# A change to a kernel

A Trainium2 kernel in Tile for eight cores. Each change is traced through the code before it is run; then its result is given, and at the end why.

## The inputs

From the reference program:

~~~python
kernel_name = 'mk_adj_resnorm_d4_adj_r2_ae16e1'
~~~

The reference program's inputs, by name, type and shape, before any split over the cores:

~~~text
x: bfloat16 [16, 512, 128]
adj: bfloat16 [512, 512]
L0_gnn_alpha_train: bfloat16 [512]
L0_gnn_w: bfloat16 [128, 128]
L0_gnn_d: bfloat16 [128]
L0_gnn_fc_in_w: bfloat16 [128, 128]
L0_gnn_fc_in_b: bfloat16 [128]
L1_gnn_W1: bfloat16 [256, 128]
L1_gnn_b1: bfloat16 [256]
L1_gnn_g1: bfloat16 [256]
L1_gnn_be1: bfloat16 [256]
L1_gnn_W2: bfloat16 [128, 256]
L1_gnn_b2: bfloat16 [128]
L1_gnn_g2: bfloat16 [128]
L1_gnn_be2: bfloat16 [128]
L2_gnn_W: bfloat16 [128, 384]
L3_gnn_W: bfloat16 [128, 128]
L3_gnn_a: bfloat16 [256, 1]
~~~

## The kernel

This version passes the check below.

~~~python
from math import comb
import concourse.bass as bass
from concourse import mybir
F32 = mybir.dt.float32
BF = mybir.dt.bfloat16
AF = mybir.ActivationFunctionType
ALU = mybir.AluOpType
AX = mybir.AxisListType
ET = mybir.EngineType
GROUPS = [list(range(8))]
DT = 0.125
EPS = 1e-5
def input_shard_spec():
    return {"x": (("core_a", "core_b", "hbm"), None, None)}
def kernel(tc, ins, outs):
    nc = tc.nc
    out = outs[0]
    x, adj = ins["x"], ins["adj"]
    V, S, P, T, D = nc.vector, nc.scalar, nc.gpsimd, nc.tensor, nc.sync
    with (
        tc.tile_pool(name="sb", bufs=1) as sb,
        tc.tile_pool(name="wk", bufs=2) as wk,
        tc.tile_pool(name="ps", bufs=1, space=bass.MemoryType.PSUM) as ps,
    ):
        ms = tc.manual_schedule(engines={ET.PE, ET.Activation, ET.DVE})
        ms.__enter__()
        def bank(tag, shape, dt=F32):
            return ps.tile(shape, dt, name="p" + tag, tag=tag)
        def blk(tile_, t, u):
            return tile_[:, t].rearrange("p (q u) -> p q u", u=4)[:, :, u]
        idf = sb.tile([128, 128], F32, name="idf")
        P.memset(idf[:], 0.0)
        P.affine_select(out=idf[:], in_=idf[:], compare_op=ALU.not_equal, fill=1.0, base=0,
                        pattern=[[-1, 128]], channel_multiplier=1)
        vv = sb.tile([128, 4, 128], BF, name="vv")
        bpad = sb.tile([128, 3, 128], BF, name="bpad")
        ctab = sb.tile([128, 8, 9], F32, name="ctab")
        va = sb.tile([128, 2, 4, 4, 33], BF, name="va")
        wh = sb.tile([128, 2, 4, 129], BF, name="wh")
        P.memset(ctab[:], 0.0)
        for k in range(8):
            for p in range(8 - k):
                P.memset(ctab[:, k, p:p + 1], DT * comb(k + p, k) + (1.0 if k == 0 and p == 0 else 0.0))
            P.memset(ctab[:, k, 8:9], float(comb(8, k)))
        hm = sb.tile([128, 4], BF, name="hm")
        P.memset(hm[:], 0.0)
        for h in range(4):
            P.memset(hm[32 * h:32 * h + 32, h:h + 1], 1.0)
        P.memset(vv[:], 0.0)
        P.memset(vv[:, :, 0:1], 1.0)
        P.memset(bpad[:], 0.0)
        P.memset(va[:, :, :, :, 32:33], 1.0)
        P.memset(wh[:, :, :, 128:129], 1.0)
        A_sb = sb.tile([128, 4, 512], BF, name="A_sb")
        x_sb = sb.tile([128, 2, 4, 128], BF, name="x_sb")
        w_sb = sb.tile([128, 128], BF, name="w_sb")
        fc_sb = sb.tile([128, 128], BF, name="fc_sb")
        al_sb = sb.tile([128, 4], BF, name="al_sb")
        d_sb = sb.tile([128, 1], F32, name="d_sb")
        d_bf = sb.tile([128, 1], BF, name="d_bf")
        fb_sb = sb.tile([128, 1], BF, name="fb_sb")
        W1_sb = sb.tile([128, 2, 128], BF, name="W1_sb")
        W2_sb = sb.tile([128, 256], BF, name="W2_sb")
        gb_bf = sb.tile([128, 6], BF, name="gb_bf")
        qkv_sb = sb.tile([128, 384], BF, name="qkv_sb")
        W3_sb = sb.tile([128, 128], BF, name="W3_sb")
        a3_sb = sb.tile([128, 2], BF, name="a3_sb")
        adjv = adj.rearrange("(p t) j -> p t j", t=4)
        D.dma_start(out=w_sb[:], in_=ins["L0_gnn_w"][:, :])
        S.dma_start(out=al_sb[:], in_=ins["L0_gnn_alpha_train"].rearrange("(p t) -> p t", t=4))
        S.dma_start(out=d_bf[:], in_=ins["L0_gnn_d"].rearrange("(p o) -> p o", o=1))
        D.dma_start(out=A_sb[:, 0:2], in_=adjv[:, 0:2])
        S.dma_start(out=A_sb[:, 2:4], in_=adjv[:, 2:4])
        D.dma_start(out=fc_sb[:], in_=ins["L0_gnn_fc_in_w"][:, :])
        D.dma_start(out=x_sb[:], in_=x.rearrange("b (p t) d -> p b t d", t=4))
        D.dma_start(out=fb_sb[:], in_=ins["L0_gnn_fc_in_b"].rearrange("(p o) -> p o", o=1))
        D.dma_start(out=W1_sb[:], in_=ins["L1_gnn_W1"].rearrange("(f p) d -> p f d", p=128))
        D.dma_start(out=W2_sb[:], in_=ins["L1_gnn_W2"][:, :])
        D.dma_start(out=W3_sb[:], in_=ins["L3_gnn_W"][:, :])
        D.dma_start(out=qkv_sb[:], in_=ins["L2_gnn_W"][:, :])
        D.dma_start(out=gb_bf[:, 0:2], in_=ins["L1_gnn_g1"].rearrange("(f p) -> p f", p=128))
        D.dma_start(out=gb_bf[:, 2:4], in_=ins["L1_gnn_be1"].rearrange("(f p) -> p f", p=128))
        D.dma_start(out=gb_bf[:, 4:5], in_=ins["L1_gnn_g2"].rearrange("(p o) -> p o", o=1))
        D.dma_start(out=gb_bf[:, 5:6], in_=ins["L1_gnn_be2"].rearrange("(p o) -> p o", o=1))
        D.dma_start(out=a3_sb[:], in_=ins["L3_gnn_a"].rearrange("(c p) o -> p (c o)", p=128))
        S.preload_act_table_set("natural_log_exp_and_others")
        def gather(dst, src, pattern="R p f -> S p R f"):
            with tc.collective(replica_groups=GROUPS, shared_outs=[dst], sems=1) as cc:
                inc = cc.remote_dma_broadcast_einops(dst, src, remote_sem=cc.sems[0], repeat=pattern)
                cc.wait_inc(cc.sems[0], inc, acquire=[dst])
        def mm(o, lhsT, rhs, start, stop):
            T.matmul(o, lhsT=lhsT, rhs=rhs, start=start, stop=stop, skip_group_check=True)
        def warm(dst, n, cols=512):
            for _ in range(n):
                T.matmul(dst[:, 0:cols], lhsT=zw[:, 0:128], rhs=zw[:, 0:cols], start=True, stop=True)
        def gather(dst, src, pattern="R p f -> S p R f"):
            with tc.collective(replica_groups=GROUPS, shared_outs=[dst], sems=1) as cc:
                inc = cc.remote_dma_broadcast_einops(dst, src, remote_sem=cc.sems[0], repeat=pattern)
                cc.wait_inc(cc.sems[0], inc, acquire=[dst])
        def mm(o, lhsT, rhs, start, stop):
            T.matmul(o, lhsT=lhsT, rhs=rhs, start=start, stop=stop, skip_group_check=True)
        def warm(dst, n, cols=512):
            for _ in range(n):
                T.matmul(dst[:, 0:cols], lhsT=zw[:, 0:128], rhs=zw[:, 0:cols], start=True, stop=True)
        pid = nc.vector.partition_id()
        zw = sb.tile([128, 512], BF, name="zw")
        V.memset(zw[:], 0.0)
        pwc = bank("A2", [128, 2, 512])
        warm(pwc[:, 0], 6)
        ones = sb.tile([128, 128], BF, name="ones")
        V.memset(ones[:], 1.0)
        eps = sb.tile([128, 1], F32, name="eps")
        V.memset(eps[:], EPS)
        idb = sb.tile([128, 128], BF, name="idb")
        V.tensor_copy(out=idb[:], in_=idf[:])
        F = sb.tile([128, 7, 128], F32, name="F")
        Rb = sb.tile([128, 9, 128], BF, name="Rb")
        cen = Rb[:, 8]
        V.tensor_scalar(out=F[:, 0], in0=idf[:], scalar1=-1.0 / 128, scalar2=None, op0=ALU.add)
        V.tensor_copy(out=cen, in_=F[:, 0])
        i875 = sb.tile([128, 128], F32, name="i875")
        V.tensor_scalar(out=i875[:], in0=idf[:], scalar1=1.0 - DT, scalar2=None, op0=ALU.mult)
        s_c = sb.tile([128, 4], F32, name="s_c")
        ns_c = sb.tile([128, 4], F32, name="ns_c")
        S.activation(out=s_c[:], in_=al_sb[:], func=AF.Exp, scale=-1.0)
        V.tensor_scalar(out=s_c[:], in0=s_c[:], scalar1=1.0, scalar2=2.0 / DT, op0=ALU.add, op1=ALU.mult)
        V.reciprocal(out=s_c[:], in_=s_c[:])
        V.tensor_scalar(out=ns_c[:], in0=s_c[:], scalar1=-1.0, scalar2=None, op0=ALU.mult)
        V.tensor_scalar(out=d_sb[:], in0=d_bf[:], scalar1=0.0, scalar2=1.0, op0=ALU.max, op1=ALU.min)
        wT = sb.tile([128, 128], F32, name="wT")
        wdT = sb.tile([128, 128], F32, name="wdT")
        pw = bank("s0", [128, 128], BF)
        T.transpose(pw[:], w_sb[:], idb[:])
        warm(pwc[:, 0], 2)
        V.tensor_copy(out=wT[:], in_=pw[:])
        V.tensor_scalar(out=wdT[:], in0=pw[:], scalar1=d_sb[:], scalar2=DT, op0=ALU.mult, op1=ALU.mult)
        W1f = sb.tile([128, 128], F32, name="W1f")
        mm(pwc[:, 1, 0:128], wT[:], wdT[:], True, False)
        mm(pwc[:, 1, 0:128], idf[:], i875[:], False, True)
        M_sb = sb.tile([128, 4, 512], BF, name="M_sb")
        MT = sb.tile([128, 4, 512], BF, name="MT")
        AT = sb.tile([128, 4, 512], BF, name="AT")
        pat = bank("A1", [128, 4, 4, 128], BF)
        pm0 = bank("A0", [128, 2, 4, 256], BF)
        pmt = [bank("s0", [128, 4, 128], BF)[:], bank("s1", [128, 4, 128], BF)[:], pm0[:, 0, :, 0:128], pm0[:, 1, :, 0:128]]
        def mscale(t, eng):
            if eng == "v":
                V.tensor_scalar(out=M_sb[:, t], in0=A_sb[:, t], scalar1=s_c[:, t:t + 1], scalar2=None, op0=ALU.mult)
            else:
                S.activation(out=M_sb[:, t], in_=A_sb[:, t], func=AF.Copy, scale=s_c[:, t:t + 1])
        def mdiag(t):
            dg = blk(M_sb, t, t)
            V.scalar_tensor_tensor(out=dg, in0=idb[:], scalar=ns_c[:, t:t + 1], in1=dg, op0=ALU.mult, op1=ALU.add)
        def atr(t):
            for mt in range(4):
                T.transpose(pat[:, t, mt], blk(A_sb, t, mt), idb[:])
        def mtr(t):
            for mt in range(4):
                T.transpose(pmt[t][:, mt], blk(M_sb, t, mt), idb[:])
        def mtev(t, eng):
            eng(out=MT[:, :, t * 128:(t + 1) * 128], in_=pmt[t])
        mscale(3, "s")
        S.copy(out=W1f[:], in_=pwc[:, 1, 0:128])
        for t in range(3):
            mscale(t, "v")
            mdiag(t)
        mdiag(3)
        atr(0)
        mtr(0)
        atr(1)
        mm(pwc[:, 0, 0:128], W1f[:], F[:, 0], True, False)
        mm(pwc[:, 0, 128:256], W1f[:], W1f[:], False, True)
        mtr(1)
        atr(2)
        mtr(2)
        atr(3)
        mtr(3)
        mtev(0, S.copy)
        mtev(1, S.copy)
        S.copy(out=F[:, 1:3], in_=pwc[:, 0, 0:256].rearrange("p (a b) -> p a b", a=2))
        mtev(2, V.tensor_copy)
        mtev(3, V.tensor_copy)
        mtb = sb.tile([128, 4, 64], BF, name="mtb")
        V.tensor_copy(out=mtb[:], in_=MT[:, :, bass.ds(pid * 64, 64)])
        mm(pwc[:, 1, 0:384], F[:, 2], F[:, 0:3], True, True)
        S.copy(out=F[:, 3:6], in_=pwc[:, 1, 0:384].rearrange("p (a b) -> p a b", a=3))
        ck = sb.tile([128, 9], F32, name="ck")
        V.tensor_copy(out=ck[:], in_=ctab[:, bass.ds(pid, 1), :].rearrange("p a c -> p (a c)"))
        cidk = sb.tile([128, 8, 128], BF, name="cidk")
        for p in range(8):
            V.tensor_scalar(out=cidk[:, p], in0=idb[:], scalar1=ck[:, p:p + 1], scalar2=None, op0=ALU.mult)
        c2 = sb.tile([128, 4, 64], BF, name="c2")
        c3 = sb.tile([128, 4, 64], BF, name="c3")
        c2all = sb.tile([128, 8, 256], BF, name="c2all")
        c3all = sb.tile([128, 4, 8, 64], BF, name="c3all")
        xT = sb.tile([128, 2, 4, 128], BF, name="xT")
        def mpow(src, dst, tag):
            pc = bank(tag, [128, 4, 64])
            for mt in range(4):
                for kt in range(4):
                    mm(pc[:, mt], blk(M_sb, kt, mt), src[:, kt], kt == 0, kt == 3)
            V.tensor_copy(out=dst[:], in_=pc[:])
        mpow(mtb, c2, "s0")
        gather(c2all[:], c2[:].rearrange("p a b -> p (a b)"))
        px = bank("s1", [128, 2, 4, 128], BF)
        for b in range(2):
            for t in range(4):
                T.transpose(px[:, b, t], x_sb[:, b, t], idb[:])
        V.tensor_copy(out=xT[:], in_=px[:])
        mm(pwc[:, 0, 0:256], F[:, 5], F[:, 0:2], True, False)
        mm(pwc[:, 0, 256:512], F[:, 5], F[:, 3:5], False, True)
        S.copy(out=F[:, 6], in_=pwc[:, 0, 0:128])
        for p, sl in ((1, 1), (2, 3), (3, 4)):
            V.tensor_copy(out=Rb[:, 8 - p], in_=F[:, sl])
        mpow(c2, c3, "s1")
        gather(c3all[:], c3[:], "R p m c -> S p m R c")
        M2T = c2all[:].rearrange("p r (m c) -> p r m c", m=4)
        M3T = c3all[:].rearrange("p m r c -> p m (r c)")
        mm(pwc[:, 1, 0:128], F[:, 5], F[:, 6], True, True)
        for q in range(4):
            (S.copy if q % 2 else V.tensor_copy)(out=Rb[:, 4 - q], in_=pwc[:, 0, q * 128:(q + 1) * 128])
        V.tensor_copy(out=Rb[:, 0], in_=pwc[:, 1, 0:128])
        fck = sb.tile([128, 128], BF, name="fck")
        fbk = sb.tile([128, 1], BF, name="fbk")
        rsel = sb.tile([128, 128], BF, name="rsel")
        V.tensor_scalar(out=fck[:], in0=fc_sb[:], scalar1=ck[:, 8:9], scalar2=None, op0=ALU.mult)
        V.tensor_scalar(out=fbk[:], in0=fb_sb[:], scalar1=ck[:, 8:9], scalar2=None, op0=ALU.mult)
        V.tensor_copy(out=rsel[:], in_=Rb[:, bass.ds(pid, 1), :].rearrange("p a c -> p (a c)"))
        MxT = sb.tile([128, 2, 4, 128], BF, name="MxT")
        M2xT = sb.tile([128, 2, 4, 128], BF, name="M2xT")
        def mx(b):
            pm = bank("s%d" % b, [128, 512])
            for mt in range(4):
                mm(pm[:], x_sb[:, b, mt], MT[:, mt], mt == 0, mt == 3)
            S.copy(out=MxT[:, b].rearrange("p a b -> p (a b)"), in_=pm[:])
        mx(0)
        pg = bank("A0", [128, 2, 512])
        for p in range(8):
            mm(pg[:, 0, 0:128], cidk[:, p], Rb[:, 8 - p], p == 0, False)
        mm(pg[:, 0, 0:128], fck[:], rsel[:], False, False)
        mm(pg[:, 0, 128:129], rsel[:], fbk[:], False, True)
        mm(pg[:, 1, 0:128], fc_sb[:], cen, True, False)
        mm(pg[:, 1, 128:129], cen, fb_sb[:], False, True)
        gk = sb.tile([128, 130], BF, name="gk")
        g8 = sb.tile([128, 130], BF, name="g8")
        gall = sb.tile([128, 8, 130], BF, name="gall")
        V.tensor_copy(out=gk[:, 0:129], in_=pg[:, 0, 0:129])
        V.memset(gk[:, 129:130], 0.0)
        gather(gall[:], gk[:])
        V.tensor_copy(out=g8[:, 0:129], in_=pg[:, 1, 0:129])
        mx(1)
        for t in range(4):
            S.copy(out=AT[:, :, t * 128:(t + 1) * 128], in_=pat[:, t])
        rsum = sb.tile([128, 4], F32, name="rsum")
        dgs = sb.tile([128, 4], F32, name="dgs")
        junk = sb.tile([128, 4, 128], F32, name="junk")
        for t in range(4):
            V.tensor_reduce(out=rsum[:, t:t + 1], in_=A_sb[:, t], axis=AX.X, op=ALU.add)
            P.tensor_tensor(out=junk[:, t], in0=blk(A_sb, t, t), in1=idf[:], op=ALU.mult)
        V.scalar_tensor_tensor(out=vv[:, :, 1], in0=rsum[:], scalar=-1.0, in1=s_c[:], op0=ALU.add, op1=ALU.mult)
        for b in range(2):
            pm = bank("s%d" % b, [128, 512])
            for mt in range(4):
                mm(pm[:], x_sb[:, b, mt], M2T[:, :, mt], mt == 0, mt == 3)
            if b:
                V.tensor_copy(out=M2xT[:, b].rearrange("p a b -> p (a b)"), in_=pm[:])
            else:
                S.copy(out=M2xT[:, b].rearrange("p a b -> p (a b)"), in_=pm[:])
        pv_ = bank("A0", [128, 2, 512])
        for t in range(4):
            for mt in range(4):
                mm(pv_[:, 0, t:t + 1], MT[:, mt, t * 128:(t + 1) * 128], vv[:, mt, 1:2], mt == 0, mt == 3)
        for mt in range(4):
            for kt in range(4):
                mm(pv_[:, 1, mt:mt + 1], blk(A_sb, kt, mt), ones[:, 0:1], kt == 0, kt == 3)
        V.tensor_copy(out=vv[:, :, 2], in_=pv_[:, 0, 0:4])
        V.tensor_reduce(out=dgs[:], in_=junk[:], axis=AX.X, op=ALU.add)
        V.tensor_tensor(out=dgs[:], in0=rsum[:], in1=dgs[:], op=ALU.subtract)
        dinv = sb.tile([128, 4], F32, name="dinv")
        V.tensor_tensor(out=dinv[:], in0=pv_[:, 1, 0:4], in1=dgs[:], op=ALU.add)
        S.activation(out=dinv[:], in_=dinv[:], func=AF.Ln, bias=1.0)
        S.activation(out=dinv[:], in_=dinv[:], func=AF.Exp, scale=-0.5)
        vT = sb.tile([128, 4, 128], BF, name="vT")
        beta = sb.tile([128, 3, 128], BF, name="beta")
        for i in range(2):
            V.tensor_copy(out=bpad[:, i, 0:3], in_=gall[:, 3 * i:3 * i + 3, 128])
        V.tensor_copy(out=bpad[:, 2, 0:2], in_=gall[:, 6:8, 128])
        V.tensor_copy(out=bpad[:, 2, 2:3], in_=g8[:, 128:129])
        pvt = bank("s0", [128, 7, 128], BF)
        for t in range(4):
            T.transpose(pvt[:, t], vv[:, t], idb[:])
        pqs = {}
        def qpart(i, r, lt, first=False, last=False):
            k = 3 * i + r
            g = g8[:, 0:128] if k == 8 else gall[:, k, 0:128]
            for t in range(4):
                for b in range(2):
                    mm(pqs[i][:, t, b], lt[:, b, t], g, first and b == 0 and t % 2 == 0,
                       last and b == 1 and t % 2 == 1)
        def qbias(i):
            for t in range(4):
                mm(pqs[i][:, t], vT[:, t], beta[:, i].unsqueeze(1).to_broadcast([128, 2, 128]), False, False)
        def m3y(i, Y):
            for t in range(4):
                for mt in range(4):
                    mm(pqs[i][:, t], M3T[:, mt, t * 128:(t + 1) * 128], Y[:, mt], False, mt == 3 and t % 2 == 1)
        def yev(i):
            Y = wk.tile([128, 4, 2, 128], BF, name="Y", tag="Y")
            V.tensor_copy(out=Y[:, 0:2], in_=pqs[i][:, 0:2])
            S.copy(out=Y[:, 2:4], in_=pqs[i][:, 2:4])
            return Y
        pqs[2] = bank("A2", [128, 4, 2, 128])
        qpart(2, 2, M2xT, first=True)
        for i in range(3):
            T.transpose(pvt[:, 4 + i], bpad[:, i], idb[:])
        V.tensor_copy(out=vT[:], in_=pvt[:, 0:4])
        S.copy(out=beta[:], in_=pvt[:, 4:7])
        qpart(2, 0, xT)
        qpart(2, 1, MxT)
        for t in range(4):
            mm(pqs[2][:, t], vT[:, t], beta[:, 2].unsqueeze(1).to_broadcast([128, 2, 128]), False, t % 2 == 1)
        Y = yev(2)
        pqs[1] = bank("A1", [128, 4, 2, 128])
        qpart(1, 0, xT, first=True)
        qpart(1, 1, MxT)
        qbias(1)
        qpart(1, 2, M2xT)
        mkT = sb.tile([128, 4, 512], BF, name="mkT")
        dgd = sb.tile([128, 4, 128], BF, name="dgd")
        for t in range(4):
            V.tensor_scalar(out=dgd[:, t], in0=idb[:], scalar1=dinv[:, t:t + 1], scalar2=None, op0=ALU.mult)
        pdb = bank("s1", [128, 512])
        mm(pdb[:], ones[:], dgd[:], True, True)
        dbc = sb.tile([128, 512], BF, name="dbc")
        S.copy(out=dbc[:], in_=pdb[:])
        m3y(1, Y)
        AhT = sb.tile([128, 4, 512], BF, name="AhT")
        def ahat(mt):
            V.tensor_scalar(out=mkT[:, mt], in0=AT[:, mt], scalar1=0.0, scalar2=None, op0=ALU.not_equal)
            dg = AT[:, mt, mt * 128:(mt + 1) * 128]
            V.tensor_tensor(out=dg, in0=dg, in1=idb[:], op=ALU.add)
            V.scalar_tensor_tensor(out=AhT[:, mt], in0=AT[:, mt], scalar=dinv[:, mt:mt + 1], in1=dbc[:], op0=ALU.mult, op1=ALU.mult)
        ahat(0)
        Y = yev(1)
        pqs[0] = bank("A0", [128, 4, 2, 128])
        qpart(0, 1, MxT, first=True)
        qpart(0, 2, M2xT)
        qpart(0, 0, xT)
        qbias(0)
        for mt in range(1, 4):
            ahat(mt)
        m3y(0, Y)
        z0 = pqs[0]
        nmk = sb.tile([128, 4, 512], BF, name="nmk")
        for mt in range(4):
            P.tensor_scalar(out=nmk[:, mt], in0=mkT[:, mt], scalar1=-1.0, scalar2=1e33, op0=ALU.add, op1=ALU.mult)
        W1T = sb.tile([128, 2, 128], BF, name="W1T")
        W2T = sb.tile([128, 2, 128], BF, name="W2T")
        W3T = sb.tile([128, 128], BF, name="W3T")
        pt = bank("s0", [128, 7, 128], BF)
        for f in range(2):
            T.transpose(pt[:, f], W1_sb[:, f], idb[:])
            T.transpose(pt[:, 2 + f], W2_sb[:, f * 128:(f + 1) * 128], idb[:])
        T.transpose(pt[:, 4], W3_sb[:], idb[:])
        for i in range(2):
            T.transpose(pt[:, 5 + i], qkv_sb[:, i * 128:(i + 1) * 128], idb[:])
        pdum = bank("A1", [128, 512])
        warm(pdum, 12)
        def stats_v(z, rs):
            n = len(z)
            st = wk.tile([128, n, 6], F32, name="lst", tag="lst%d" % n)
            mv = wk.tile([128, n, 2], F32, name="lmv", tag="lmv%d" % n)
            for t in range(n):
                V.bn_stats(out=st[:, t], in_=z[t])
            for t in range(n):
                V.bn_aggr(out=mv[:, t], in_=st[:, t])
            return mv
        def rstd(rs, var, scale=1.0):
            S.activation(out=rs, in_=var, func=AF.Ln, bias=eps[:], scale=scale)
            S.activation(out=rs, in_=rs, func=AF.Exp, scale=-0.5)
        def stats_s(z):
            n = len(z)
            sq = wk.tile([128, n], F32, name="lsq", tag="lsq%d" % n)
            jk = wk.tile([128, n, 128], BF, name="ljk", tag="ljk%d" % n)
            for t in range(n):
                S.activation(out=jk[:, t], in_=z[t], func=AF.Square, accum_out=sq[:, t:t + 1])
            return sq
        x1 = sb.tile([128, 2, 4, 128], BF, name="x1")
        rsA = wk.tile([128, 4], F32, name="rsA", tag="rsA")
        rsB = wk.tile([128, 4], F32, name="rsB", tag="rsB")
        mvA = stats_v([z0[:, t, b] for t in (0, 1) for b in (0, 1)], rsA)
        sqB = stats_s([z0[:, t, b] for t in (2, 3) for b in (0, 1)])
        rstd(rsA[:], mvA[:, :, 1])
        rstd(rsB[:], sqB[:], 1.0 / 128)
        for rs_, t0 in ((rsA, 0), (rsB, 2)):
            V.tensor_tensor(out=x1[:, :, t0:t0 + 2].rearrange("p b t d -> p t b d"), in0=z0[:, t0:t0 + 2],
                            in1=rs_[:].rearrange("p (t b) -> p t b", b=2).unsqueeze(3).to_broadcast([128, 2, 2, 128]), op=ALU.mult)
        S.copy(out=W1T[:], in_=pt[:, 0:2])
        S.copy(out=W2T[:], in_=pt[:, 2:4])
        S.copy(out=W3T[:], in_=pt[:, 4])
        qkT = sb.tile([128, 2, 128], BF, name="qkT")
        S.copy(out=qkT[:], in_=pt[:, 5:7])
        mh = sb.tile([128, 4, 128], BF, name="mh")
        qz = sb.tile([128, 4, 128], BF, name="qz")
        P.tensor_tensor(out=qz[:], in0=qkT[:, 0].unsqueeze(1).to_broadcast([128, 4, 128]), in1=hm[:].unsqueeze(2).to_broadcast([128, 4, 128]), op=ALU.mult)
        gb = sb.tile([128, 6], F32, name="gb")
        aggT = sb.tile([128, 2, 512], BF, name="aggT")
        hps = [bank("A%d" % (f + 1), [128, 2, 512]) for f in range(2)]
        st1 = sb.tile([128, 2, 2, 6], F32, name="st1")
        def agg(b):
            pm = bank("s%d" % b, [128, 512])
            for mt in range(4):
                mm(pm[:], x1[:, b, mt], AhT[:, mt], mt == 0, mt == 3)
            S.copy(out=aggT[:, b], in_=pm[:])
        def hid(b):
            for f in range(2):
                mm(hps[f][:, b], W1T[:, f], aggT[:, b], True, True)
                V.bn_stats(out=st1[:, f, b], in_=hps[f][:, b])
        agg(0)
        agg(1)
        hid(0)
        hid(1)
        st1a = sb.tile([128, 8, 24], F32, name="st1a")
        gather(st1a[:], st1[:].rearrange("p a b c -> p (a b c)"))
        W3e = sb.tile([128, 129], BF, name="W3e")
        wa1 = sb.tile([128, 128], BF, name="wa1")
        pwa = bank("s1", [128, 132])
        mm(pwa[:, 0:128], W3T[:], cen, True, False)
        mm(pwa[:, 128:130], W3T[:], a3_sb[:], False, True)
        V.tensor_copy(out=W3e[:, 0:128], in_=pwa[:, 0:128])
        V.tensor_copy(out=W3e[:, 128:129], in_=pwa[:, 129:130])
        V.tensor_copy(out=wa1[:], in_=pwa[:, 128:129].to_broadcast([128, 128]))
        V.tensor_copy(out=gb[:], in_=gb_bf[:])
        pmh = bank("s0", [128, 4, 128])
        for h in range(4):
            mm(pmh[:, h], qz[:, h], qkT[:, 1], h == 0, h == 3)
        S.copy(out=mh[:], in_=pmh[:])
        pdum = bank("s1", [128, 512])
        warm(pdum, 10)
        mv1 = sb.tile([128, 2, 2], F32, name="mv1")
        st1c = sb.tile([128, 2, 8, 12], F32, name="st1c")
        V.tensor_copy(out=st1c[:].rearrange("p f r c -> p r f c"), in_=st1a[:].rearrange("p r (f c) -> p r f c", f=2))
        for f in range(2):
            V.bn_aggr(out=mv1[:, f], in_=st1c[:, f].rearrange("p r c -> p (r c)"))
        rs1 = sb.tile([128, 2], F32, name="rs1")
        sc1 = sb.tile([128, 2], F32, name="sc1")
        nsh1 = sb.tile([128, 2], F32, name="nsh1")
        sh1 = sb.tile([128, 1], F32, name="sh1")
        rstd(rs1[:], mv1[:, :, 1])
        V.tensor_tensor(out=sc1[:], in0=rs1[:], in1=gb[:, 0:2], op=ALU.mult)
        V.tensor_tensor(out=nsh1[:], in0=sc1[:], in1=mv1[:, :, 0], op=ALU.mult)
        V.tensor_tensor(out=sh1[:], in0=gb[:, 2:3], in1=nsh1[:, 0:1], op=ALU.subtract)
        V.tensor_tensor(out=nsh1[:, 1:2], in0=nsh1[:, 1:2], in1=gb[:, 3:4], op=ALU.subtract)
        h_sb = sb.tile([128, 2, 2, 512], BF, name="h_sb")
        po = bank("A0", [128, 2, 512])
        st2 = sb.tile([128, 2, 6], F32, name="st2")
        oT = sb.tile([128, 2, 512], BF, name="oT")
        for b in range(2):
            S.activation(out=h_sb[:, 0, b], in_=hps[0][:, b], func=AF.Relu, scale=sc1[:, 0:1], bias=sh1[:])
            V.tensor_scalar(out=h_sb[:, 1, b], in0=hps[1][:, b], scalar1=sc1[:, 1:2], scalar2=nsh1[:, 1:2], op0=ALU.mult, op1=ALU.max)
        warm(pdum, 4)
        for b in range(2):
            for f in range(2):
                mm(po[:, b], W2T[:, f], h_sb[:, f, b], f == 0, f == 1)
        for b in range(2):
            V.bn_stats(out=st2[:, b], in_=po[:, b])
            S.copy(out=oT[:, b], in_=po[:, b])
        st2a = sb.tile([128, 8, 12], F32, name="st2a")
        gather(st2a[:], st2[:].rearrange("p a b -> p (a b)"))
        pz = bank("A2", [128, 2, 2, 2, 128])
        for h in range(2):
            for b in range(2):
                mm(pz[:, h, b], idb[:], x1[:, b, 2 * h:2 * h + 2], b == 0, False)
        warm(pdum, 8)
        mv2 = sb.tile([128, 2], F32, name="mv2")
        V.bn_aggr(out=mv2[:], in_=st2a[:].rearrange("p r c -> p (r c)"))
        rs2 = sb.tile([128, 1], F32, name="rs2")
        sc2 = sb.tile([128, 1], F32, name="sc2")
        sh2 = sb.tile([128, 1], F32, name="sh2")
        rstd(rs2[:], mv2[:, 1:2])
        csc = sb.tile([128, 128], BF, name="csc")
        csh = sb.tile([128, 128], BF, name="csh")
        V.tensor_tensor(out=sc2[:], in0=rs2[:], in1=gb[:, 4:5], op=ALU.mult)
        V.tensor_scalar(out=csc[:], in0=cen, scalar1=sc2[:], scalar2=None, op0=ALU.mult)
        V.tensor_tensor(out=sh2[:], in0=sc2[:], in1=mv2[:, 0:1], op=ALU.mult)
        V.tensor_tensor(out=sh2[:], in0=gb[:, 5:6], in1=sh2[:], op=ALU.subtract)
        V.tensor_scalar(out=csh[:], in0=cen, scalar1=sh2[:], scalar2=None, op0=ALU.mult)
        x2 = sb.tile([128, 2, 4, 128], BF, name="x2")
        for b in range(2):
            for h in range(2):
                for t in range(2):
                    mm(pz[:, h, b, t], oT[:, b, (2 * h + t) * 128:(2 * h + t + 1) * 128], csc[:], False, False)
        for h in range(2):
            mm(pz[:, h], ones[:], csh[:].unsqueeze(1).unsqueeze(1).to_broadcast([128, 2, 2, 128]), False, True)
        x2T = sb.tile([128, 2, 4, 128], BF, name="x2T")
        yT = sb.tile([128, 2, 4, 512], BF, name="yT")
        z2 = sb.tile([128, 2, 4, 128], F32, name="z2")
        x3 = sb.tile([128, 2, 4, 128], BF, name="x3")
        x3T = sb.tile([128, 2, 4, 128], BF, name="x3T")
        z3 = sb.tile([128, 2, 4, 128], F32, name="z3")
        x4 = sb.tile([128, 2, 4, 128], BF, name="x4")
        outv = out.rearrange("(r b) (p t) d -> b p r t d", b=2, t=4)
        rs_l = sb.tile([128, 2, 2, 2], F32, name="rs_l")
        pdum = bank("s1", [128, 512])
        warm(pdum, 12)
        for b in range(2):
            mvA = stats_v([pz[:, 0, b, t] for t in range(2)], None)
            sqB = stats_s([pz[:, 1, b, t] for t in range(2)])
            S.activation(out=rs_l[:, 1, b], in_=sqB[:], func=AF.Ln, bias=eps[:], scale=1.0 / 128)
            S.activation(out=rs_l[:, 0, b], in_=mvA[:, :, 1], func=AF.Ln, bias=eps[:])
            S.activation(out=rs_l[:, :, b], in_=rs_l[:, :, b], func=AF.Exp, scale=-0.5)
        def x2_apply(b):
            V.tensor_tensor(out=x2[:, b].rearrange("p (h t) d -> p h t d", h=2), in0=pz[:, :, b],
                            in1=rs_l[:, :, b].unsqueeze(3).to_broadcast([128, 2, 2, 128]), op=ALU.mult)
        px2, pys, pvv = {}, {}, {}
        def x2_tr(b, tag):
            px2[b] = bank(tag, [128, 4, 128], BF)
            for t in range(4):
                T.transpose(px2[b][:, t], x2[:, b, t], idb[:])
        def x2_ev(b):
            V.tensor_copy(out=x2T[:, b], in_=px2[b][:])
        def y_mm(b, hs, tag):
            pm = bank(tag, [128, len(hs), 512])
            for i, h in enumerate(hs):
                mm(pm[:, i], mh[:, h], x2T[:, b], True, True)
                pys[(b, h)] = pm[:, i]
        def y_ev(b, h, eng):
            (S.copy if eng == "s" else V.tensor_copy)(out=yT[:, b, h], in_=pys[(b, h)])
        def v_mm(b, tag):
            pm = pvv[b] = bank(tag, [128, 4, 128])
            for t in range(4):
                mm(pm[:, t], x2T[:, b, t], qkv_sb[:, 256:384], t == 0, t == 3)
        def v_ev(b):
            V.tensor_copy(out=va[:, b, :, :, 0:32], in_=pvv[b][:].rearrange("p t (h e) -> p t h e", h=4))
        chunks = [(b, ih, hp, jp) for b in range(2) for ih in range(2) for hp in range(2) for jp in range(2)]
        MSPLIT = (0, 1, 3, 7, 14)
        pscs, pvs, pexs, PTs = {}, {}, {}, {}
        def scores(n):
            b, ih, hp, jp = chunks[n]
            psc = pscs[n] = bank("A%d" % (n % 2), [128, 2, 2, 256])
            mm(psc[:, 0], idb[:], nmk[:, 2 * jp:2 * jp + 2, ih * 256:(ih + 1) * 256], True, False)
            for j in range(2):
                for h in range(2):
                    mm(psc[:, h, j], x2T[:, b, 2 * jp + j], yT[:, b, 2 * hp + h, ih * 256:(ih + 1) * 256], h == 1 and j == 0, j == 1)
        def exps(n):
            pexs[n] = wk.tile([128, 2, 2, 256], BF, name="pex", tag="pex", bufs=5)
            S.activation(out=pexs[n][:], in_=pscs[n][:], func=AF.Exp, scale=float(1.0 / 32 ** 0.5))
        def masks(n):
            b, ih, hp, jp = chunks[n]
            PTs[n] = pexs[n]
            m = mkT[:, 2 * jp:2 * jp + 2, ih * 256:(ih + 1) * 256]
            if n in MSPLIT:
                for j, e in enumerate((V, P)):
                    e.tensor_tensor(out=pexs[n][:, 1, j], in0=pexs[n][:, 1, j], in1=m[:, j], op=ALU.mult)
            else:
                (V if n == 15 else P).tensor_tensor(out=pexs[n][:, 1], in0=pexs[n][:, 1], in1=m, op=ALU.mult)
        def pv_mm(n):
            b, ih, hp, jp = chunks[n]
            if hp == 0 and jp == 0:
                pvs[(b, ih)] = bank("s%d" % ih, [128, 2, 4, 33])
            pv = pvs[(b, ih)]
            for j in range(2):
                for t in range(2):
                    for h in range(2):
                        mm(pv[:, t, 2 * hp + h], PTs[n][:, h, j, t * 128:(t + 1) * 128], va[:, b, 2 * jp + j, 2 * hp + h],
                           hp == 0 and jp == 0 and j == 0 and t == 0 and h == 0, hp == 1 and jp == 1 and j == 1 and t == 1 and h == 1)
        mv2s = {}
        def z2_fin(b, ih):
            pv = pvs[(b, ih)]
            rec = wk.tile([128, 2, 4, 1], F32, name="rec", tag="rec")
            V.reciprocal(out=rec[:], in_=pv[:, :, :, 32:33])
            zs = z2[:, b, 2 * ih:2 * ih + 2]
            V.tensor_tensor(out=zs.rearrange("p t (h e) -> p t h e", h=4), in0=pv[:, :, :, 0:32], in1=rec[:].to_broadcast([128, 2, 4, 32]), op=ALU.mult)
            V.tensor_tensor(out=zs, in0=zs, in1=x2[:, b, 2 * ih:2 * ih + 2], op=ALU.add)
        def z2_stats(b, ih):
            mv2s[(b, ih)] = stats_v([z2[:, b, 2 * ih + t] for t in range(2)], None)
        rs2s = {}
        def z2_rstd(b, ih):
            rs2s[(b, ih)] = wk.tile([128, 2], F32, name="rs2_", tag="rs2_")
            rstd(rs2s[(b, ih)][:], mv2s[(b, ih)][:, :, 1])
        def x3_apply(b, ih):
            mv, rs_ = mv2s[(b, ih)], rs2s[(b, ih)]
            for t in range(2):
                V.tensor_scalar(out=x3[:, b, 2 * ih + t], in0=z2[:, b, 2 * ih + t], scalar1=mv[:, t, 0:1], scalar2=rs_[:, t:t + 1],
                                op0=ALU.subtract, op1=ALU.mult)
        r1 = [sb.tile([128, 512], BF, name="r1_%d" % b) for b in range(2)]
        e2 = sb.tile([128, 2, 4], F32, name="e2")
        f2 = sb.tile([128, 2, 4], F32, name="f2")
        pus, ps1s, pws = {}, {}, {}
        px3 = {}
        def x3_tr(b, ih, tag):
            px3[(b, ih)] = bank(tag, [128, 2, 128], BF)
            for t in range(2):
                T.transpose(px3[(b, ih)][:, t], x3[:, b, 2 * ih + t], idb[:])
        def x3_ev(b, ih):
            V.tensor_copy(out=x3T[:, b, 2 * ih:2 * ih + 2], in_=px3[(b, ih)][:])
        def l3_mm(b, ih, tag):
            pm = bank(tag, [128, 2, 512])
            ps1s[(b, ih)] = pm[:, 0, 0:256]
            pws[(b, ih)] = pm[:, 1, 0:258].rearrange("p (t c) -> p t c", t=2)
            mm(ps1s[(b, ih)], wa1[:], x3T[:, b, 2 * ih:2 * ih + 2], True, True)
            for t in range(2):
                mm(pws[(b, ih)][:, t], x3T[:, b, 2 * ih + t], W3e[:], t == 0, t == 1)
        def l3_r1(b, ih):
            S.activation(out=r1[b][:, ih * 256:(ih + 1) * 256], in_=ps1s[(b, ih)], func=AF.Exp, scale=0.8)
        def l3_ef(b, ih):
            S.activation(out=e2[:, b, 2 * ih:2 * ih + 2], in_=pws[(b, ih)][:, :, 128], func=AF.Exp)
            S.activation(out=f2[:, b, 2 * ih:2 * ih + 2], in_=pws[(b, ih)][:, :, 128], func=AF.Exp, scale=0.2)
        def l3_whev(b, ih, eng):
            (S.copy if eng == "s" else V.tensor_copy)(out=wh[:, b, 2 * ih:2 * ih + 2, 0:128], in_=pws[(b, ih)][:, :, 0:128])
        started = set()
        gms = {}
        def l3_gmv(b, jt, c0, c1, eng=V):
            gt = wk.tile([128, 512], BF, name="gt", tag="gt", bufs=4)
            gm = gms[(b, jt, c0)] = sb.tile([128, 512], BF, name="gm%d%d%d" % (b, jt, c0))
            V.tensor_scalar(out=gt[:, c0:c1], in0=r1[b][:, c0:c1], scalar1=e2[:, b, jt:jt + 1], scalar2=f2[:, b, jt:jt + 1], op0=ALU.mult, op1=ALU.max)
            eng.tensor_tensor(out=gm[:, c0:c1], in0=gt[:, c0:c1], in1=mkT[:, jt, c0:c1], op=ALU.mult)
        def l3_gmp(b, jt, c0, c1):
            gm = gms[(b, jt, c0)]
            if b not in pus:
                pus[b] = bank("A0" if b else "A2", [128, 4, 256])
            for t in range(c0 // 128, c1 // 128):
                first = (b, t // 2) not in started
                started.add((b, t // 2))
                mm(pus[b][:, t, 0:129], gm[:, t * 128:(t + 1) * 128], wh[:, b, jt], first, jt == 3 and t % 2 == 1)
        def l3_gm(b, jt, c0, c1, eng=V):
            l3_gmv(b, jt, c0, c1, eng)
            l3_gmp(b, jt, c0, c1)
        sq3 = {}
        rs3 = {}
        def l3_z(b, ih):
            pu = pus[b]
            rec = wk.tile([128, 2, 1], F32, name="rec3", tag="rec3")
            V.reciprocal(out=rec[:], in_=pu[:, 2 * ih:2 * ih + 2, 128:129])
            for t in range(2):
                V.scalar_tensor_tensor(out=z3[:, b, 2 * ih + t], in0=pu[:, 2 * ih + t, 0:128], scalar=rec[:, t], in1=x3[:, b, 2 * ih + t], op0=ALU.mult, op1=ALU.add)
        def l3_rstd(b, ih):
            rs3[(b, ih)] = wk.tile([128, 2], F32, name="rs3_", tag="rs3_")
            sq = stats_s([z3[:, b, 2 * ih + t] for t in range(2)])
            rstd(rs3[(b, ih)][:], sq[:], 1.0 / 128)
        def l3_out(b, ih):
            s_ = slice(2 * ih, 2 * ih + 2)
            V.tensor_tensor(out=x4[:, b, s_], in0=z3[:, b, s_], in1=rs3[(b, ih)][:].unsqueeze(2).to_broadcast([128, 2, 128]), op=ALU.mult)
            allx = sb.tile([128, 8, 256], BF, name="allx%d%d" % (b, ih))
            gather(allx[:], x4[:, b, s_].rearrange("p a b -> p (a b)"))
            av = allx[:].rearrange("p r (t d) -> p r t d", t=2)
            D.dma_start(out=outv[b, :, 0:4, s_], in_=av[:, 0:4])
            D.dma_start(out=outv[b, :, 4:8, s_], in_=av[:, 4:8])
        def l3_x4s(b, ih):
            for t in range(2):
                S.activation(out=x4[:, b, 2 * ih + t], in_=z3[:, b, 2 * ih + t], func=AF.Copy, scale=rs3[(b, ih)][:, t:t + 1])
        def l3_x4(b, ih):
            s_ = slice(2 * ih, 2 * ih + 2)
            V.tensor_tensor(out=x4[:, b, s_], in0=z3[:, b, s_], in1=rs3[(b, ih)][:].unsqueeze(2).to_broadcast([128, 2, 128]), op=ALU.mult)
        def l3_send(b):
            dst = [sb.tile([128, 8, 256], BF, name="allx%d%d" % (b, ih)) for ih in range(2)]
            with tc.collective(replica_groups=GROUPS, shared_outs=[t[:] for t in dst], sems=2) as cc:
                incs = [cc.remote_dma_broadcast_einops(dst[ih][:], x4[:, b, 2 * ih:2 * ih + 2].rearrange("p a b -> p (a b)"),
                                                       remote_sem=cc.sems[ih], repeat="R p f -> S p R f") for ih in range(2)]
                for ih in range(2):
                    cc.wait_inc(cc.sems[ih], incs[ih], acquire=[dst[ih][:]])
            for ih in range(2):
                av = dst[ih][:].rearrange("p r (t d) -> p r t d", t=2)
                D.dma_start(out=outv[b, :, 0:4, 2 * ih:2 * ih + 2], in_=av[:, 0:4])
                (S if b else D).dma_start(out=outv[b, :, 4:8, 2 * ih:2 * ih + 2], in_=av[:, 4:8])
        x2_apply(0)
        x2_tr(0, "s1")
        x2_ev(0)
        x2_apply(1)
        y_mm(0, [0], "s0")
        y_mm(0, [1], "s1")
        y_ev(0, 0, "s")
        y_ev(0, 1, "v")
        scores(0)
        scores(1)
        y_mm(0, [2, 3], "A2")
        v_mm(0, "s1")
        x2_tr(1, "s0")
        def gm_pair(b, j0, j1, c0, c1):
            gts = []
            for jt in (j0, j1):
                gt = wk.tile([128, 512], BF, name="gt", tag="gt", bufs=4)
                V.tensor_scalar(out=gt[:, c0:c1], in0=r1[b][:, c0:c1], scalar1=e2[:, b, jt:jt + 1], scalar2=f2[:, b, jt:jt + 1], op0=ALU.mult, op1=ALU.max)
                gts.append(gt)
            for jt, gt in zip((j0, j1), gts):
                gm = gms[(b, jt, c0)] = sb.tile([128, 512], BF, name="gm%d%d%d" % (b, jt, c0))
                V.tensor_tensor(out=gm[:, c0:c1], in0=gt[:, c0:c1], in1=mkT[:, jt, c0:c1], op=ALU.mult)
        fa = {
            0: lambda: y_ev(0, 2, "s"),
            3: lambda: y_ev(1, 0, "s"),
            6: lambda: (z2_rstd(0, 0), y_ev(1, 2, "s")),
            10: lambda: (z2_rstd(0, 1), l3_r1(0, 0), l3_ef(0, 0)),
        }
        fv = {
            0: lambda: (y_ev(0, 3, "v"), v_ev(0)),
            1: lambda: x2_ev(1),
            3: lambda: y_ev(1, 1, "v"),
            5: lambda: (z2_fin(0, 0), z2_stats(0, 0)),
            6: lambda: y_ev(1, 3, "v"),
            7: lambda: x3_apply(0, 0),
            8: lambda: v_ev(1),
            9: lambda: (z2_fin(0, 1), x3_ev(0, 0), z2_stats(0, 1)),
            10: lambda: l3_whev(0, 0, "v"),
            11: lambda: x3_apply(0, 1),
            12: lambda: x3_ev(0, 1),
            13: lambda: (gm_pair(0, 0, 1, 0, 512), l3_whev(0, 1, "v")),
            14: lambda: gm_pair(0, 2, 3, 0, 512),
        }
        fp = {
            2: lambda: y_mm(1, [0, 1], "A2"),
            5: lambda: y_mm(1, [2, 3], "A2"),
            7: lambda: v_mm(1, "A2"),
            8: lambda: x3_tr(0, 0, "A2"),
            9: lambda: l3_mm(0, 0, "A2"),
            11: lambda: x3_tr(0, 1, "A2"),
            12: lambda: l3_mm(0, 1, "A2"),
            14: lambda: (l3_gmp(0, 0, 0, 512), l3_gmp(0, 1, 0, 512)),
            15: lambda: l3_gmp(0, 2, 0, 512),
        }
        done = set()
        def pv_upto(n):
            for i in range(n + 1):
                if i not in done:
                    done.add(i)
                    pv_mm(i)
        for n in range(16):
            exps(n)
            if n in fa:
                fa[n]()
            if 0 < n < 15:
                scores(n + 1)
            masks(n) if n in MSPLIT else None
            if n in fv:
                fv[n]()
            None if n in MSPLIT else masks(n)
            if n == 15:
                z2_fin(1, 0)
            if n == 12:
                fp[n]()
            pv_upto(n - 1 if n in (4, 8) or n >= 14 else n - 2)
            if n in fp and n != 12:
                fp[n]()
            if n == 12:
                l3_r1(0, 1)
                l3_ef(0, 1)
        pv_upto(15)
        l3_gmp(0, 3, 0, 512)
        rec0 = sb.tile([128, 4, 1], F32, name="rec0")
        V.reciprocal(out=rec0[:], in_=pus[0][:, :, 128:129])
        z2_fin(1, 1)
        z2_stats(1, 0)
        z2_stats(1, 1)
        for t in range(4):
            S.activation(out=z3[:, 0, t], in_=pus[0][:, t, 0:128], func=AF.Copy, scale=rec0[:, t])
        for ih in range(2):
            zs = z3[:, 0, 2 * ih:2 * ih + 2]
            P.tensor_tensor(out=zs, in0=zs, in1=x3[:, 0, 2 * ih:2 * ih + 2], op=ALU.add)
        z2_rstd(1, 0)
        z2_rstd(1, 1)
        nb = sb.tile([128, 2, 1], F32, name="nb")
        m11, r11 = mv2s[(1, 1)], rs2s[(1, 1)]
        x3_apply(1, 0)
        V.scalar_tensor_tensor(out=nb[:], in0=m11[:, :, 0:1], scalar=-1.0, in1=r11[:].unsqueeze(2), op0=ALU.mult, op1=ALU.mult)
        V.tensor_scalar(out=x3[:, 1, 3], in0=z2[:, 1, 3], scalar1=m11[:, 1, 0:1], scalar2=r11[:, 1:2], op0=ALU.subtract, op1=ALU.mult)
        S.activation(out=x3[:, 1, 2], in_=z2[:, 1, 2], func=AF.Identity, scale=r11[:, 0:1], bias=nb[:, 0])
        px = bank("s0", [128, 4, 128], BF)
        for t in (0, 1, 3, 2):
            T.transpose(px[:, t], x3[:, 1, t], idb[:])
        sq00 = stats_s([z3[:, 0, t] for t in range(2)])
        V.tensor_copy(out=x3T[:, 1], in_=px[:])
        rs0 = sb.tile([128, 4], F32, name="rs0")
        rstd(rs0[:, 0:2], sq00[:], 1.0 / 128)
        def x4p(ih):
            s_ = slice(2 * ih, 2 * ih + 2)
            P.tensor_tensor(out=x4[:, 0, s_], in0=z3[:, 0, s_], in1=rs0[:, s_].unsqueeze(2).to_broadcast([128, 2, 128]), op=ALU.mult)
        x4p(0)
        pr1 = bank("s1", [128, 512])
        pe_ = bank("A2", [128, 4])
        plw = bank("A1", [128, 4, 128])[:]
        mm(pr1[:], wa1[:], x3T[:, 1], True, True)
        for t in range(4):
            mm(pe_[:, t:t + 1], x3T[:, 1, t], W3e[:, 128:129], t == 0, t == 3)
        for t in range(4):
            mm(plw[:, t], x3T[:, 1, t], W3e[:, 0:128], t == 0, t == 3)
        S.activation(out=r1[1][:], in_=pr1[:], func=AF.Exp, scale=0.8)
        S.activation(out=e2[:, 1], in_=pe_[:], func=AF.Exp)
        S.activation(out=f2[:, 1], in_=pe_[:], func=AF.Exp, scale=0.2)
        mv01 = stats_v([z3[:, 0, t] for t in range(2, 4)], None)
        rstd(rs0[:, 2:4], mv01[:, :, 1])
        x4p(1)
        l3_send(0)
        nf = sb.tile([128, 1], F32, name="nf")
        V.tensor_scalar(out=nf[:], in0=f2[:, 1, 3:4], scalar1=-1.0, scalar2=None, op0=ALU.mult)
        V.tensor_copy(out=wh[:, 1, :, 0:128], in_=plw)
        pr = bank("s0", [128, 512])
        mm(pr[:], idb[:], nmk[:, 3], True, False)
        mm(pr[:], idb[:], r1[1][:], False, True)
        gm3 = sb.tile([128, 512], BF, name="gm3")
        S.activation(out=gm3[:], in_=pr[:], func=AF.Relu, scale=e2[:, 1, 3:4], bias=nf[:])
        wf = sb.tile([128, 129], BF, name="wf")
        S.activation(out=wf[:, 0:128], in_=plw[:, 3], func=AF.Copy, scale=f2[:, 1, 3:4])
        S.copy(out=wf[:, 128:129], in_=f2[:, 1, 3:4])
        pus[1] = bank("A0", [128, 4, 256])
        def tail_mm(lo):
            c0 = 0 if lo else 256
            for jt in range(3):
                for t in range(c0 // 128, c0 // 128 + 2):
                    mm(pus[1][:, t, 0:129], gms[(1, jt, c0)][:, t * 128:(t + 1) * 128], wh[:, 1, jt], jt == 0 and t % 2 == 0, False)
            for t in range(c0 // 128, c0 // 128 + 2):
                mm(pus[1][:, t, 0:129], gm3[:, t * 128:(t + 1) * 128], wh[:, 1, 3], False, False)
                mm(pus[1][:, t, 0:129], mkT[:, 3, t * 128:(t + 1) * 128], wf[:], False, t % 2 == 1)
        gm_pair(1, 0, 1, 0, 256)
        l3_gmv(1, 2, 0, 256)
        tail_mm(True)
        gm_pair(1, 0, 1, 256, 512)
        l3_gmv(1, 2, 256, 512, P)
        l3_z(1, 0)
        l3_rstd(1, 0)
        tail_mm(False)
        l3_x4(1, 0)
        l3_z(1, 1)
        l3_rstd(1, 1)
        l3_x4(1, 1)
        l3_send(1)
        ms.__exit__(None, None, None)
~~~

## The check

Each version is built for the chip and then run in the instruction-level simulator with its race detector on. The run must end, and the outputs must be finite and agree with the reference within bounds. A version can fail by a data race, a semaphore race, a deadlock, NaN or inf, wrong values, a read of memory that it has not written, or a refusal by the build. The simulator fills memory that was never written with NaN and refuses most reads of bytes that still belong to an earlier tile. Tile gives a tile its slot at its first write; tiles of one tag take their slots in the order in which the code first writes them, while other ready work may be reordered; a deadlock over slots is found when the kernel is built.

## Change 1, to the kernel above

~~~diff
--- before.py
+++ after.py
@@ -10,6 +10,7 @@
 GROUPS = [list(range(8))]
 DT = 0.125
 EPS = 1e-5
+SAFE = 6
 def input_shard_spec():
     return {"x": (("core_a", "core_b", "hbm"), None, None)}
 def kernel(tc, ins, outs):
@@ -430,11 +431,32 @@
         V.tensor_copy(out=W3e[:, 0:128], in_=pwa[:, 0:128])
         V.tensor_copy(out=W3e[:, 128:129], in_=pwa[:, 129:130])
         V.tensor_copy(out=wa1[:], in_=pwa[:, 128:129].to_broadcast([128, 128]))
+        wa2 = sb.tile([128, 2], F32, name="wa2")
+        V.tensor_copy(out=wa2[:], in_=pwa[:, 128:130])
         V.tensor_copy(out=gb[:], in_=gb_bf[:])
         pmh = bank("s0", [128, 4, 128])
         for h in range(4):
             mm(pmh[:, h], qz[:, h], qkT[:, 1], h == 0, h == 3)
         S.copy(out=mh[:], in_=pmh[:])
+        gr = sb.tile([128, 4, 128], BF, name="gr")
+        grj = sb.tile([128, 4, 128], BF, name="grj")
+        bq = sb.tile([128, 6], F32, name="bq")
+        bqb = sb.tile([128, 6], BF, name="bqb")
+        bok = sb.tile([128, 6], F32, name="bok")
+        bnd = sb.tile([128, 6], F32, name="bnd")
+        bsum = sb.tile([128, 1], F32, name="bsum")
+        bint = sb.tile([128, 1], mybir.dt.int32, name="bint")
+        P.memset(bnd[:, 0:4], 14570.0)
+        P.memset(bnd[:, 4:6], 13.4)
+        pgr = bank("s1", [128, 4, 128])
+        for h in range(4):
+            mm(pgr[:, h], mh[:, h], mh[:, h], h == 0, h == 3)
+        S.copy(out=gr[:], in_=pgr[:])
+        pgr = bank("s0", [128, 4, 128])
+        for h in range(4):
+            mm(pgr[:, h], gr[:, h], gr[:, h], h == 0, h == 3)
+        for h in range(4):
+            S.activation(out=grj[:, h], in_=pgr[:, h], func=AF.Square, accum_out=bq[:, h:h + 1])
         pdum = bank("s1", [128, 512])
         warm(pdum, 10)
         mv1 = sb.tile([128, 2, 2], F32, name="mv1")
@@ -467,6 +489,15 @@
             S.copy(out=oT[:, b], in_=po[:, b])
         st2a = sb.tile([128, 8, 12], F32, name="st2a")
         gather(st2a[:], st2[:].rearrange("p a b -> p (a b)"))
+        V.tensor_tensor(out=bq[:, 4:6], in0=wa2[:], in1=wa2[:], op=ALU.mult)
+        V.tensor_copy(out=bqb[:], in_=bq[:])
+        pbd = bank("s1", [128, 6])
+        mm(pbd[:], ones[:], bqb[:], True, True)
+        V.tensor_tensor(out=bok[:], in0=pbd[:], in1=bnd[:], op=ALU.is_le)
+        V.tensor_reduce(out=bsum[:], in_=bok[:], axis=AX.X, op=ALU.add)
+        V.tensor_copy(out=bint[:], in_=bsum[:])
+        safe = nc.values_load(bint[0:1, 0:1], engines=[ET.PE, ET.Activation, ET.DVE, ET.Pool], min_val=0, max_val=6,
+                              skip_runtime_bounds_check_because="the sum of six comparison results")
         pz = bank("A2", [128, 2, 2, 2, 128])
         for h in range(2):
             for b in range(2):
@@ -664,9 +695,14 @@
                 D.dma_start(out=outv[b, :, 0:4, 2 * ih:2 * ih + 2], in_=av[:, 0:4])
                 (S if b else D).dma_start(out=outv[b, :, 4:8, 2 * ih:2 * ih + 2], in_=av[:, 4:8])
         x2_apply(0)
+        x2_apply(1)
+        ms.__exit__(None, None, None)
+        with tc.If(safe < SAFE):
+            V.memset(mh[:], 0.0)
+        ms = tc.manual_schedule(engines={ET.PE, ET.Activation, ET.DVE})
+        ms.__enter__()
         x2_tr(0, "s1")
         x2_ev(0)
-        x2_apply(1)
         y_mm(0, [0], "s0")
         y_mm(0, [1], "s1")
         y_ev(0, 0, "s")
~~~

### Trace

1. The hunks, in order.
 - Hunk 1: constant `SAFE = 6`.
 - Hunk 2: `wa2` copied from `pwa` (tag s1). New tiles `gr`, `grj`, `bq`, `bqb`, `bok`, `bnd`, `bsum`, `bint`. Two Gram products in `pgr`, first in s1, then in s0.
 - Hunk 3: after the `st2a` gather, `pbd = bank("s1", [128, 6])`, one matmul, a comparison, a reduce, a cast and `values_load` on four engines.
 - Hunk 4: `x2_apply(1)` moves up. The manual schedule is left and re-entered around `with tc.If(safe < SAFE): V.memset(mh[:], 0.0)`.

2. PSUM space first. The `ps` pool has `bufs=1`. Tags A0, A1 and A2 hold at most two banks each: `[128, 2, 512]` fp32 is 4 KiB. Tags s0 and s1 hold one 2 KiB bank each. The sum is 3*2 + 2 = 8 banks, all of PSUM. The new tiles are `[128, 4, 128]` fp32 = 2048 bytes and `[128, 6]` = 24 bytes, padded to one bank. No tag grows, so there is no space refusal. Every new PSUM tile must, however, take turns with the others on s0 or s1.

3. SBUF growth: `gr` and `grj` are 4*128*2 = 1024 bytes each per partition, and the rest are a few words. Growth is small.

4. Hunk 2 on tag s1: does `pgr` take s1 while `pwa` is still needed? The readers of `pwa` are the two `W3e` copies, the `wa1` copy and the new `V.tensor_copy(out=wa2[:], in_=pwa[:, 128:130])`. All stand before `pgr = bank("s1", ...)`, and none stands after. The first `mm(pgr[:, 0], mh[:, 0], mh[:, 0], True, False)` waits for those DVE reads, and those reads wait for nothing later. Next on s1 is `pdum`, whose first write is in `warm(pdum, 10)`. It waits for `S.copy(out=gr[:], in_=pgr[:])`, which is already behind it. The order is sound.

5. Hunk 2 on tag s0: `pmh` is read by `S.copy(out=mh[:], in_=pmh[:])`. The second `pgr` in s0 is written after the `gr` copy, and is read by four `AF.Square` activations. The next s0 tile is in `y_mm(0, [0], "s0")`, far later. Sound.

6. Accumulation flags of `pgr`: h = 0 has start True, h = 1 and 2 have neither, h = 3 has stop. The four columns of 128 are disjoint in one bank. As the Trainium skill states on PSUM, the first matmul clears the bank's bits, and later ones find clear bits on their columns and overwrite. The values are right.

7. Are the new operands written before they are read? `bq[:, 0:4]` comes from the four `accum_out` writes and `bq[:, 4:6]` from `wa2*wa2`, so `bqb` copies six written columns. `bnd` is filled by two Pool memsets to SBUF, 0:4 and 4:6. `bok` reads one PSUM input (`pbd`) and one SBUF input, within the rule that VectorE takes at most one tensor input from PSUM. `bint[0:1, 0:1]` is written by the cast of `bsum`. No unwritten byte is read.

8. Hunk 3 on tag s1. Which tile holds the slot when `pbd` asks for it? In source order around it:
 - `pdum = bank("s1", [128, 512])`, then `warm(pdum, 10)`;
 - in the hidden layer, `warm(pdum, 4)`;
 - `gather(st2a[:], ...)`;
 - new: `pbd = bank("s1", [128, 6])`, `mm(pbd[:], ones[:], bqb[:], True, True)`;
 - `pz = bank("A2", ...)` and four identity matmuls;
 - `warm(pdum, 8)`;
 - later, `pdum = bank("s1", [128, 512])`, `warm(pdum, 12)`.

 The name `pdum` is not rebound between `pbd` and `warm(pdum, 8)`. So those eight matmuls write the same `pdum` tile whose first write was in `warm(pdum, 10)`.

9. Is the old `pdum` free by the time of `mm(pbd[:], ...)`? A tile's release depends on all its accessors. Its accessors are 10 + 4 + 8 = 22 matmuls, and eight of them stand after `mm(pbd[:], ...)`. With one buffer on s1, `pbd` gets its slot at its first write, which must wait for that release.

10. Can the eight late matmuls run ahead of `mm(pbd[:], ...)`? Both are TensorE instructions. At this point the manual schedule opened with `engines={ET.PE, ET.Activation, ET.DVE}` is still open: its exit in the diff comes only after `x2_apply(1)`. PE therefore keeps the code's order, with `mm(pbd)` before `warm(pdum, 8)`. The cycle is: `mm(pbd)` waits for the release of `pdum`; the release waits for `warm(pdum, 8)`; that stands behind `mm(pbd)` on PE. Nothing in another engine's stream can break it.

11. Could the pool simply hand over the slot when `bank("s1")` is called? The call does not assign a slot, and the old tile still has accesses to come. Did the starting kernel have this shape? There, no other s1 tile stands between `warm(pdum, 10)` and `warm(pdum, 8)`: the intervening tiles are `po` on A0 and `pz` on A2. The new `pbd` is the only intruder.

12. Hunk 4, briefly. `x2_apply(1)` reads `pz` and `rs_l[:, :, 1]`, both complete before it, and writes `x2[:, 1]`, which is read later by `x2_tr(1, "s0")`. The conditional `V.memset(mh[:], 0.0)` comes before the only later readers, the `y_mm` matmuls, and it does not execute if all six comparisons hold. Whether the bounds 14570 and 13.4 hold for the drawn inputs cannot be computed from the page. How leaving and re-entering the manual schedule behaves is not printed. The bounds are not reached before the cycle of step 10.

13. Weighing. The hold on tag s1 is independent of data and timing and is met while slots are being allocated, before any simulation. The bounds and the runtime branch are only possible concerns and come later. The forecast is a deadlock over the s1 slot, found at the build: `pbd` needs the bank that `pdum` keeps until `warm(pdum, 8)`, which is queued behind it on PE.

Verdict before the run: it deadlocks (chance of passing: 3 in 100).

### Result

The version deadlocked.

~~~text
concourse.bass_interp.DeadlockException: Deadlock detected!
Tile ps1_848 (needed by I-849, InstMatmult from kernel.py::102) is waiting for a slot of tag 's1' of pool 'ps' (bufs=1); all of that tag's slots are held by ps1_795.
If the tiles on a line above must be live at the same time, raise bufs= for their tag or give some of them another tag.
Core 0, ins I-850, InstTensorTensor from kernel.py::496 deadlocked waiting for instruction I-849, InstMatmult from kernel.py::102 to complete in instruction I-850
Core 0, ins I-851, InstTensorReduce from kernel.py::497 deadlocked waiting for instruction I-850, InstTensorTensor from kernel.py::496 to complete in instruction I-851
Core 0, ins I-852, InstTensorCopy from kernel.py::498 deadlocked waiting for instruction I-851, InstTensorReduce from kernel.py::497 to complete in instruction I-852
Core 0, ins I-854, InstTensorLoad from kernel.py::499 deadlocked waiting for instruction I-852, InstTensorCopy from kernel.py::498 to complete in instruction I-854
Core 0, ins I-855, InstTensorLoad from kernel.py::499 deadlocked waiting for instruction I-852, InstTensorCopy from kernel.py::498 to complete in instruction I-855
Core 0, ins I-856, InstTensorLoad from kernel.py::499 deadlocked waiting for instruction I-849, InstMatmult from kernel.py::102 to start in instruction I-856
Core 0, ins I-860, InstMatmult from kernel.py::102 deadlocked waiting for instruction I-856, InstTensorLoad from kernel.py::499 to start in instruction I-860
Core 0, ins I-861, InstMatmult from kernel.py::102 deadlocked waiting for instruc
~~~

## Trying a fix

Step 10 found this fault: ps1_848, first written by matmul I-849, is pbd, and ps1_795 is pdum, held for warm(pdum, 8). The repair must supply a bank free by then: s0, whose last tile ends with the four Square reads that bqb already needs.

~~~diff
--- before.py
+++ after.py
@@ -492,5 +492,5 @@
         V.tensor_tensor(out=bq[:, 4:6], in0=wa2[:], in1=wa2[:], op=ALU.mult)
         V.tensor_copy(out=bqb[:], in_=bq[:])
-        pbd = bank("s1", [128, 6])
+        pbd = bank("s0", [128, 6])
         mm(pbd[:], ones[:], bqb[:], True, True)
         V.tensor_tensor(out=bok[:], in0=pbd[:], in1=bnd[:], op=ALU.is_le)
~~~

On s0 the order becomes second pgr, pbd, then y_mm(0, [0], "s0"), with every earlier reader ahead of the next first write, so the cycle is gone. The tile fits the existing bank, and PSUM stays at eight banks. What remains is what the deadlock hid: values_load on four engines, the If between two manual schedules, and whether the six bounds hold for the drawn inputs. These cannot be settled from the page, but nothing printed speaks against them. Chance of passing: 77 in 100.

The patched version passed the check.

The patched version passed, which confirms that s0 is free for `pbd` and that nothing else in the change fails the check; it was not run on a chip. The patch cures the fault and gives up no part of the change. On s0, `pbd` follows the `AF.Square` reads, which the chain through `bqb` already required, so no order is added. Whether the arm of `tc.If` was taken is not shown.

## Why change 1 failed

The deciding rule is Tile's slot rule, with the code's `bufs=1`: a one-slot tile is freed only after its last access, and the next tile of the tag needs the slot at its first write. Before the change no other s1 tile was first written between `warm(pdum, 10)` and `warm(pdum, 8)`, so keeping the code's order on PE did no harm.

On a chip. The build stops while the instructions are being ordered, so no program exists and nothing reaches a chip.

The trace in hindsight. The forecast was right, and by the reported cause. Steps 8 to 10 decided it, and their counts hold: 10 + 4 + 8 = 22 matmuls, eight of them behind `pbd`.

Step 12 left two doubts, the bounds 14570 and 13.4 and the manual schedule's exit and re-entry around `tc.If`. Both stand unchanged in the patched version, which passed, so neither stops the check there; whether the arm is taken is not shown.

To carry over. When a new tile is put on a one-slot tag inside a manually ordered stretch, find the tag's current tile and its last access in the code, fillers such as `warm(pdum, 8)` included. The new tile's first write waits for that access, so the build deadlocks where the access stands behind that write on the same ordered engine or otherwise waits for it.
